# Cellular-automaton update with alive mask, then a residual two-convolution block

A Trainium2 kernel in raw Bass, and a series of changes to it. Each change is traced through the code, then its result is given.

The kernel walks 32 images, each as 16 pairs (`PAIRS`) that hold 16 rows apiece, with every engine running the same software-pipelined `walk` over steps and the stages offset by the `LAG_` constants. GpSimd forms Sobel strips from `xs`, the scalar and vector queues split them into high and low parts, and the tensor queue multiplies the gathered `perc` by `wa_hi` and `wa_lo`, then forms the update and both 3x3 convolutions in PSUM. The vector queue adds the randomly masked update to `x`, writes the alpha comparison to `above`, and pools its neighbours after a trip through `alpha_d`; the resulting mask returns through `mask_d` as `alive_b`. The sync queue issues the loads, stores and DRAM trips, while the scalar queue issues the perception gathers. Counting semaphores, with waits computed from image and pair or block by `val`, and the order within each queue place every producer ahead of its readers and the readers of every ring slot ahead of its reuse.

## The inputs

The reference program's inputs, by name, type and shape:

~~~text
x: float32 [32, 16, 256, 256]
L0_conv_rand_u: float32 [256, 256]
L0_conv_W1: float32 [128, 48]
L0_conv_b1: float32 [128]
L0_conv_W2: float32 [16, 128]
L0_conv_b2: float32 [16]
L1_conv_w1: float32 [16, 16, 3, 3]
L1_conv_b1: float32 [16]
L1_conv_w2: float32 [16, 16, 3, 3]
L1_conv_b2: float32 [16]
~~~

## The kernel

This version passes the check below.

~~~python
from contextlib import ExitStack
import numpy as np
import concourse.bass as bass
from concourse import mybir
B, C, H, W = 32, 16, 256, 256
HID = 128
TROWS = 4
TP = 4
PAIRS = H // (TROWS * TP)
GROUPS = 8
HALF = 64
BLOCKS = PAIRS // 2
STRIP = 4
WP = W + 2
WH = W // 2
HP = WH + 2
KINDS = 3
PARTS = 2 * KINDS
KROWS = PARTS * C
NPAIR = B * PAIRS
NBLOCK = B * BLOCKS
N = TP * WH
ALPHA = 3
XRING, ORING, YRING = 8, 2, 4
CHUNKS = TP
LAG_XP = 1
LAG_ROWS = 2
LAG_POOL = 3
LAG_ALIVE = 4
LAG_C1 = 5
LAG_C2 = 6
BI_HID, BI_DELTA, BI_C1, BI_C1_TOP, BI_C1_LAST, BI_C2 = range(6)
def build_program(nc, xs_d, xl_d, ru_d, wa_d, w2_d, g1_d, g1v_d, g2_d, bias_d, out_d):
    f32, f32r, bf16 = mybir.dt.float32, mybir.dt.float32r, mybir.dt.bfloat16
    ALU = mybir.AluOpType
    ACT = mybir.ActivationFunctionType
    alpha_d = nc.dram_tensor("alpha_scratch", (B, H // 2 + 2, 4, WH), bf16).ap()
    mask_d = nc.dram_tensor("mask_scratch", (B, PAIRS, GROUPS, TP, WH), bf16).ap()
    ctx = ExitStack()
    with ctx:
        def sb(name, shape, dt=f32):
            return ctx.enter_context(nc.sbuf_tensor(name, shape, dt))
        def pb(name, shape):
            return ctx.enter_context(nc.psum_tensor(name, shape, f32))
        def sem(name):
            return ctx.enter_context(nc.semaphore(name))
        wa = sb("wa", [KROWS, HID])
        wa_hi = sb("wa_hi", [KROWS, HID], f32r)
        wa_lo = sb("wa_lo", [KROWS, HID], f32r)
        w2 = sb("w2", [HID, 2, 32])
        g1 = sb("g1", [128, 2, 2, 2, 32])
        g1v = sb("g1v", [128, 2, 2, 2, 32])
        g2 = sb("g2", [128, 2, 2, 2, 32])
        bias = sb("bias", [128, 6])
        upd = sb("upd", [128, PAIRS, N], bf16)
        xs = sb("xs", [128, 2, STRIP + 2, WP])
        diff = sb("diff", [128, STRIP + 2, WP])
        duo = sb("duo", [128, STRIP + 1, W + 1])
        sx = sb("sx", [128, STRIP, 2, WH])
        sy = sb("sy", [128, STRIP, 2, WH])
        parts = sb("parts", [128, 2, PARTS, STRIP * W], f32r)
        perc = sb("perc", [KROWS, 2, TP, TROWS, 2, WH], f32r)
        hid = sb("hid", [HID, GROUPS, N])
        delta = sb("delta", [128, N])
        x = sb("x", [128, XRING, TP, HP])
        above = sb("above", [128, 2, N], bf16)
        nb = sb("nb", [8, 2, 3, 2, 2, HP], bf16)
        m1 = sb("m1", [8, 2, HP], bf16)
        m2 = sb("m2", [8, 2, 2, HP], bf16)
        m3 = sb("m3", [8, 2, WH], bf16)
        alive = sb("alive", [8, 2, 4 * WH], bf16)
        alive_b = sb("alive_b", [128, 2, N], bf16)
        st0 = sb("st0", [128, HP])
        st1 = sb("st1", [128, 2 * TP, HP])
        st2 = sb("st2", [128, 2 * TP, HP])
        o1 = sb("o1", [128, ORING, TP, HP])
        y = sb("y", [128, YRING, N])
        ps_hid = [pb(f"ps_hid{n}", [HID, 2, N]) for n in range(2)]
        ps_delta = pb("ps_delta", [128, N])
        ps_c1 = pb("ps_c1", [128, N])
        ps_c2 = pb("ps_c2", [128, N])
        ps_top = pb("ps_top", [128, N])
        s_const = sem("s_const")
        s_ru = [sem(f"s_ru{n}") for n in range(2)]
        s_upd = sem("s_upd")
        s_zero = sem("s_zero")
        s_wsplit = sem("s_wsplit")
        s_alpha0 = sem("s_alpha0")
        s_xs = [sem(f"s_xs{n}") for n in range(2)]
        s_xl = [sem(f"s_xl{n}") for n in range(2)]
        s_dx = sem("s_dx")
        s_tx = sem("s_tx")
        s_sx = sem("s_sx")
        s_dy = sem("s_dy")
        s_ty = sem("s_ty")
        s_sy = sem("s_sy")
        s_hi = [sem(f"s_hi{n}") for n in range(KINDS)]
        s_lo = [sem(f"s_lo{n}") for n in range(KINDS)]
        s_perc = [[sem(f"s_perc{n}_{t}") for t in range(TP)] for n in range(2)]
        s_hmm = sem("s_hmm")
        s_hev = sem("s_hev")
        s_dmm = sem("s_dmm")
        s_dev = sem("s_dev")
        s_x1 = sem("s_x1")
        s_above = sem("s_above")
        s_aw = [sem(f"s_aw{n}") for n in range(2)]
        s_nb = [sem(f"s_nb{n}") for n in range(2)]
        s_m1, s_m2, s_m3 = (sem(f"s_m{n}") for n in range(1, 4))
        s_alive = sem("s_alive")
        s_mw = sem("s_mw")
        s_mb = [sem(f"s_mb{n}") for n in range(2)]
        s_x2 = sem("s_x2")
        s_st0 = sem("s_st0")
        s_st1 = sem("s_st1")
        s_c1 = sem("s_c1")
        s_top = sem("s_top")
        s_topev = sem("s_topev")
        s_o1 = sem("s_o1")
        s_c2 = sem("s_c2")
        s_y = sem("s_y")
        s_out = [sem(f"s_out{n}") for n in range(2)]
        s_sp_gate = sem("s_sp_gate")
        ru0 = hid[:].rearrange("p r n -> p (r n)")
        ru1 = x[:].rearrange("p q t w -> p (q t w)")
        block = ctx.enter_context(nc.Block())
        def val(i, per_image, offset):
            return i * per_image + offset
        def after(eng, semaphore, i, per_image, offset):
            v = val(i, per_image, offset)
            if isinstance(i, int) and v <= 0:
                return
            eng.wait_ge(semaphore, v)
        def gated(eng, gate, semaphore, i, per_image, offset):
            v = val(i, per_image, offset)
            if isinstance(i, int):
                if v > 0:
                    eng.wait_ge(semaphore, v)
                return
            eng.wait_ge(semaphore, v)
            eng.sem_inc(gate, 1)
        def there(i, q, of=NPAIR, per_image=PAIRS):
            return not isinstance(i, int) or 0 <= i * per_image + q < of
        def source(kind, b):
            columns = xs[:, b % 2, 1:1 + STRIP, 1:1 + W].rearrange("p r (h e) -> p r e h", e=2)
            return (sx[:], sy[:], columns)[kind]
        def part(kind, b):
            return parts[:, b % 2, kind, :].rearrange("p (r e h) -> p r e h", r=STRIP, e=2)
        def walk(eng, step):
            for s in range(-6, PAIRS):
                step(0, s)
            with eng.Fori(1, B - 1) as i:
                for j in range(PAIRS):
                    step(i, j)
            for j in range(PAIRS + LAG_C2 + 4):
                step(B - 1, j)
        @block.sync
        def _(sp):
            def load_block(i, b):
                if not there(i, b, NBLOCK, BLOCKS):
                    return
                gated(sp, s_sp_gate, s_dy, i, BLOCKS, b - 1)
                gated(sp, s_sp_gate, s_lo[2], i, BLOCKS, b - 1)
                sp.dma_start(xs[:, b % 2].rearrange("p r w -> p (r w)"),
                             xs_d[val(i, BLOCKS, b)]).then_inc(s_xs[b % 2], 16)
            load_block(0, 0)
            for dst, src in ((wa, wa_d), (w2, w2_d), (g1, g1_d), (g1v, g1v_d), (g2, g2_d), (bias, bias_d)):
                sp.dma_start(dst[:], src).then_inc(s_const, 16)
            half = PAIRS // 2 * N
            for n, buf in enumerate((ru0, ru1)):
                sp.dma_start(
                    buf[:, 0:half],
                    ru_d[:, n * half:(n + 1) * half].unsqueeze(1).to_broadcast([GROUPS, C, half]),
                ).then_inc(s_ru[n], 16)
                if n == 0:
                    load_block(0, 1)
            sp.wait_ge(s_zero, 1)
            sp.dma_start(alpha_d[:, 0:H // 2 + 2:H // 2 + 1].rearrange("b r g w -> b r (g w)"),
                         above[0:B]
                         ).then_inc(s_alpha0, 16)
            def load_pairs(i, q):
                if not there(i, q):
                    return
                gated(sp, s_sp_gate, s_y, i, PAIRS, q + 1 - XRING + 1)
                slot = q % XRING
                sp.dma_start(x[:, slot:slot + 2, :, 1:1 + WH].rearrange("p q t w -> p (q t) w"),
                             xl_d[val(i, BLOCKS, q // 2)].rearrange("p (t w) -> p t w", t=2 * TP)
                             ).then_inc(s_xl[q // 2 % 2], 16)
            def write_alpha(i, q):
                if not there(i, q):
                    return
                gated(sp, s_sp_gate, s_above, i, PAIRS, q + 1)
                img, j = i + q // PAIRS, q % PAIRS
                rows = alpha_d[img, 1 + 8 * j:1 + 8 * j + 8]
                rows = bass.AP(tensor=rows.tensor, offset=rows.offset, ap=[[WH, GROUPS], [GROUPS * WH, TP], [1, WH]])
                sp.dma_start(rows, above[ALPHA::C, q % 2].rearrange("p (t w) -> p t w", t=TP)
                             ).then_inc(s_aw[q % 2], 16)
            def load_neighbours(i, q):
                if not there(i, q):
                    return
                img, j = i + q // PAIRS, q % PAIRS
                for p in (q, q + 1) if j < PAIRS - 1 else (q,):
                    gated(sp, s_sp_gate, s_aw[p % 2], i, 16 * PAIRS // 2, 16 * (p // 2 + 1))
                gated(sp, s_sp_gate, s_m2, i, PAIRS, q - 1)
                src = alpha_d[img, 8 * j:8 * j + 8]
                src = bass.AP(tensor=src.tensor, offset=src.offset, ap=[[4 * WH, 8], [WH, 12], [1, WH]])
                sp.dma_start(nb[:, q % 2, :, :, :, 1:1 + WH].rearrange("p r e l w -> p (r e l) w"), src).then_inc(s_nb[q % 2], 16)
            def write_mask(i, q):
                if not there(i, q):
                    return
                gated(sp, s_sp_gate, s_alive, i, PAIRS, q + 1)
                img, j = i + q // PAIRS, q % PAIRS
                sp.dma_start(mask_d[img, j].rearrange("g t w -> t g w"), alive[:, q % 2, :]).then_inc(s_mw, 16)
            def load_mask(i, q):
                if not there(i, q):
                    return
                img, j = i + q // PAIRS, q % PAIRS
                gated(sp, s_sp_gate, s_mw, i, 16 * PAIRS, 16 * (q + 1))
                gated(sp, s_sp_gate, s_x2, i, PAIRS, q - 1)
                src = mask_d[img, j].rearrange("g t w -> g (t w)").unsqueeze(1).to_broadcast([GROUPS, C, N])
                sp.dma_start(alive_b[:, q % 2], src).then_inc(s_mb[q % 2], 16)
            def store_pairs(i, q):
                if not there(i, q):
                    return
                gated(sp, s_sp_gate, s_y, i, PAIRS, q + 2)
                slot = q % YRING
                sp.dma_start(out_d[val(i, BLOCKS, q // 2)],
                             y[:, slot:slot + 2, :].rearrange("p q n -> p (q n)")).then_inc(s_out[q // 2 % 2], 16)
            def step(i, j):
                even = j % 2 == 0
                write_alpha(i, j - LAG_XP)
                write_mask(i, j - LAG_POOL)
                if even:
                    load_pairs(i, j)
                elif not isinstance(i, int) or i or j > -3:
                    load_block(i, (j + 5) // 2)
                load_neighbours(i, j - LAG_ROWS)
                load_mask(i, j - LAG_POOL)
                if even:
                    store_pairs(i, j - LAG_C2 - 2)
            sp.wait_ge(s_zero, 2)
            sp.wait_ge(s_alpha0, 16)
            walk(sp, step)
            for n in range(2):
                sp.wait_ge(s_out[n], 16 * NBLOCK // 2)
        @block.gpsimd
        def _(pool):
            def columns(src):
                return src.rearrange("p r (h e) -> p r h e", e=2)
            def by_parity(dst):
                return dst[:].rearrange("p r e h -> p r h e")
            def sobel_x(i, b):
                if not there(i, b, NBLOCK, BLOCKS):
                    return
                src = xs[:, b % 2]
                after(pool, s_xs[b % 2], i, 16 * BLOCKS // 2, 16 * (b // 2 + 1))
                after(pool, s_ty, i, BLOCKS, b)
                pool.tensor_tensor(diff[:, :, 0:W], src[:, :, 2:WP], src[:, :, 0:W], ALU.subtract).then_inc(s_dx, 1)
                after(pool, s_dx, i, BLOCKS, b + 1)
                after(pool, s_sy, i, BLOCKS, b)
                pool.tensor_tensor(duo[:, :, 0:W], diff[:, 0:STRIP + 1, 0:W], diff[:, 1:STRIP + 2, 0:W],
                                   ALU.add).then_inc(s_tx, 1)
                after(pool, s_tx, i, BLOCKS, b + 1)
                after(pool, s_lo[0], i, BLOCKS, b)
                pool.tensor_tensor(by_parity(sx), columns(duo[:, 0:STRIP, 0:W]), columns(duo[:, 1:STRIP + 1, 0:W]),
                                   ALU.add).then_inc(s_sx, 1)
            def sobel_y(i, b):
                if not there(i, b, NBLOCK, BLOCKS):
                    return
                src = xs[:, b % 2]
                after(pool, s_tx, i, BLOCKS, b + 1)
                pool.tensor_tensor(diff[:, 0:STRIP, :], src[:, 2:STRIP + 2, :], src[:, 0:STRIP, :],
                                   ALU.subtract).then_inc(s_dy, 1)
                after(pool, s_dy, i, BLOCKS, b + 1)
                after(pool, s_sx, i, BLOCKS, b + 1)
                pool.tensor_tensor(duo[:, 0:STRIP, 0:W + 1], diff[:, 0:STRIP, 0:W + 1], diff[:, 0:STRIP, 1:WP],
                                   ALU.add).then_inc(s_ty, 1)
                after(pool, s_ty, i, BLOCKS, b + 1)
                after(pool, s_lo[1], i, BLOCKS, b)
                pool.tensor_tensor(by_parity(sy), columns(duo[:, 0:STRIP, 0:W]), columns(duo[:, 0:STRIP, 1:1 + W]),
                                   ALU.add).then_inc(s_sy, 1)
            def step(i, j):
                if j % 2 == 0:
                    sobel_x(i, (j + 4) // 2)
                else:
                    sobel_y(i, (j + 3) // 2)
            walk(pool, step)
        @block.scalar
        def _(act):
            def hidden(i, q, m):
                if not there(i, q):
                    return
                after(act, s_hmm, i, CHUNKS * PAIRS, CHUNKS * q + m + 1)
                if m == 0:
                    after(act, s_dmm, i, PAIRS, q)
                nc.scalar.activation(hid[:, :, m * WH:(m + 1) * WH], ps_hid[m % 2][:].rearrange("p n (g w) -> p (n g) w", w=WH), ACT.Relu,
                                     bias=bias[:, BI_HID:BI_HID + 1]).then_inc(s_hev, 1)
            def gather_perception(i, q, tiles):
                if not there(i, q):
                    return
                b = q // 2
                if 0 in tiles:
                    for kind in range(KINDS):
                        after(act, s_lo[kind], i, BLOCKS, b + 1)
                for t in tiles:
                    after(act, s_hmm, i, CHUNKS * PAIRS, CHUNKS * (q - 2) + t + 1)
                    g = TP * (q % 2) + t
                    act.dma_start(
                        perc[:, q % 2, t].rearrange("k r e w -> k (r e w)").bitcast(f32),
                        parts[C * g:C * g + C, b % 2, :, :].bitcast(f32),
                    ).then_inc(s_perc[q % 2][t], 16)
            def split_hi(i, b, kind):
                if not there(i, b, NBLOCK, BLOCKS):
                    return
                if kind == 0:
                    after(act, s_sx, i, BLOCKS, b + 1)
                elif kind == 1:
                    after(act, s_sy, i, BLOCKS, b + 1)
                else:
                    after(act, s_xs[b % 2], i, 16 * BLOCKS // 2, 16 * (b // 2 + 1))
                    for n in range(2):
                        for t in range(TP):
                            after(act, s_perc[n][t], i, 16 * BLOCKS, 16 * (b - 1))
                nc.scalar.activation(part(kind, b), source(kind, b), ACT.Copy).then_inc(s_hi[kind], 1)
            def conv1_out(i, q):
                if not there(i, q):
                    return
                j, slot = q % PAIRS, q % ORING
                tile = TP * (q % 2)
                def relu(out, src, first=0, column=BI_C1):
                    return nc.scalar.activation(out, src, ACT.Relu,
                                                bias=bias[first:first + src.shape[0], column:column + 1])
                after(act, s_c2, i, PAIRS, q - 1)
                if j == 0:
                    after(act, s_top, i, 1, q // PAIRS + 1)
                    relu(st2[HALF:128, tile, 1:1 + WH], ps_top[HALF:128, 0:WH], HALF, BI_C1_TOP).then_inc(s_topev, 1)
                after(act, s_c1, i, PAIRS, q + 1)
                src = ps_c1[:].rearrange("p (t w) -> p t w", t=TP)
                relu(st2[0:HALF, tile:tile + TP, 1:1 + WH], src[0:HALF])
                if tile == 0:
                    relu(st2[HALF:128, 1:1 + TP, 1:1 + WH], src[HALF:128], HALF)
                else:
                    relu(st2[HALF:128, tile + 1:tile + TP, 1:1 + WH], src[HALF:128, 0:TP - 1], HALF)
                if j == PAIRS - 1:
                    relu(o1[:, slot, 0:TP - 1, 1:1 + WH], src[:, 0:TP - 1])
                    relu(o1[:, slot, TP - 1, 1:1 + WH], src[:, TP - 1], 0, BI_C1_LAST).then_inc(s_o1, 1)
                    return
                if tile:
                    relu(st2[HALF:128, 0, 1:1 + WH], src[HALF:128, TP - 1], HALF)
                relu(o1[:, slot, :, 1:1 + WH], src).then_inc(s_o1, 1)
            def step(i, j):
                odd = j % 2
                b = (j + 3) // 2 if odd else (j + 2) // 2
                gather_perception(i, j + 1, (0, 1))
                if isinstance(i, int) and i == 0 and j == 0:
                    act.wait_ge(s_const, 96)
                    act.wait_ge(s_upd, 2)
                    act.wait_ge(s_zero, 2)
                hidden(i, j, 0)
                hidden(i, j, 1)
                gather_perception(i, j + 1, (2, 3))
                split_hi(i, b, 2 if odd else 1)
                hidden(i, j, 2)
                hidden(i, j, 3)
                if odd:
                    split_hi(i, b, 0)
                conv1_out(i, j - LAG_C1)
            walk(act, step)
        @block.vector
        def _(dve):
            dve.memset(above[:], 0.0).then_inc(s_zero, 1)
            for buf in (o1[:], st2[:]):
                for column in (0, HP - 1):
                    dve.memset(buf[..., column:column + 1], 0.0)
            dve.memset(st0[:], 0.0)
            dve.memset(nb[:], 0.0)
            half = PAIRS // 2
            for n, buf in enumerate((ru0, ru1)):
                dve.wait_ge(s_ru[n], 16)
                dve.tensor_scalar(upd[:, n * half:(n + 1) * half, :].rearrange("p j n -> p (j n)"),
                                  buf[:, 0:half * N], 0.5, None, ALU.is_lt).then_inc(s_upd, 1)
            dve.wait_ge(s_upd, 2)
            dve.memset(x[:, :, :, 0:1], 0.0)
            dve.memset(x[:, :, :, HP - 1:HP], 0.0).then_inc(s_zero, 1)
            dve.wait_ge(s_const, 96)
            dve.tensor_copy(wa_hi[:], wa[:]).then_inc(s_wsplit, 1)
            dve.wait_ge(s_wsplit, 1)
            dve.tensor_tensor(wa_lo[:], wa[:], wa_hi[:].bitcast(f32), ALU.subtract).then_inc(s_wsplit, 1)
            def split_lo(i, b, kind):
                if not there(i, b, NBLOCK, BLOCKS):
                    return
                after(dve, s_hi[kind], i, BLOCKS, b + 1)
                dve.tensor_tensor(part(KINDS + kind, b), source(kind, b), part(kind, b).bitcast(f32),
                                  ALU.subtract).then_inc(s_lo[kind], 1)
            def masked_delta(i, q):
                if not there(i, q):
                    return
                j = q % PAIRS
                after(dve, s_dmm, i, PAIRS, q + 1)
                after(dve, s_x1, i, PAIRS, q)
                dve.scalar_tensor_tensor(out=delta[:], in0=ps_delta[:], scalar=bias[:, BI_DELTA:BI_DELTA + 1],
                                         in1=upd[:, j, :],
                                         op0=ALU.add, op1=ALU.mult).then_inc(s_dev, 1)
            def make_x1(i, q):
                if not there(i, q):
                    return
                after(dve, s_dev, i, PAIRS, q + 1)
                after(dve, s_xl[q // 2 % 2], i, 16 * BLOCKS // 2, 16 * (q // 4 + 1))
                here = x[:, q % XRING, :, 1:1 + WH]
                dve.tensor_tensor(here, here, delta[:].rearrange("p (t w) -> p t w", t=TP), ALU.add).then_inc(s_x1, 1)
            def compare(i, q):
                if not there(i, q):
                    return
                after(dve, s_x1, i, PAIRS, q + 1)
                after(dve, s_aw[q % 2], i, 16 * PAIRS // 2, 16 * (q // 2))
                dve.tensor_scalar(above[:, q % 2].rearrange("p (t w) -> p t w", t=TP), x[:, q % XRING, :, 1:1 + WH],
                                  0.1, None, ALU.is_gt).then_inc(s_above, 1)
            def make_alive(i, q):
                if not there(i, q):
                    return
                rows = nb[:, q % 2]
                after(dve, s_nb[q % 2], i, 16 * PAIRS // 2, 16 * (q // 2 + 1))
                dve.tensor_tensor(m1[:], rows[:, 1, :, 0], rows[:, 1, :, 1], ALU.max).then_inc(s_m1, 1)
                after(dve, s_m1, i, PAIRS, q + 1)
                dve.tensor_tensor(m2[:, :, 0], m1[:], rows[:, 0, :, 1], ALU.max)
                dve.tensor_tensor(m2[:, :, 1], m1[:], rows[:, 2, :, 0], ALU.max).then_inc(s_m2, 1)
                after(dve, s_m2, i, PAIRS, q + 1)
                dve.tensor_tensor(m3[:], m2[:, 0, :, 1:1 + WH], m2[:, 1, :, 1:1 + WH], ALU.max).then_inc(s_m3, 1)
                after(dve, s_m3, i, PAIRS, q + 1)
                after(dve, s_mw, i, 16 * PAIRS, 16 * (q - 1))
                mask = alive[:, q % 2, :].rearrange("p (e l w) -> p e l w", e=2, l=2)
                dve.tensor_tensor(mask[:, 0], m3[:], m2[:, 1, :, 0:WH], ALU.max)
                dve.tensor_tensor(mask[:, 1], m3[:], m2[:, 0, :, 2:HP], ALU.max).then_inc(s_alive, 1)
            def apply_alive(i, q):
                if not there(i, q):
                    return
                j, slot, tile = q % PAIRS, q % XRING, TP * (q % 2)
                after(dve, s_mb[q % 2], i, 16 * PAIRS // 2, 16 * (q // 2 + 1))
                here = x[:, slot, :, 1:1 + WH]
                mask = alive_b[:, q % 2].rearrange("p (t w) -> p t w", t=TP)
                dve.tensor_tensor(here, here, mask, ALU.mult).then_inc(s_x2, 1)
                after(dve, s_x2, i, PAIRS, q + 1)
                after(dve, s_c1, i, PAIRS, q - 1)
                dve.tensor_copy(st1[HALF:128, tile:tile + TP, :], x[HALF:128, slot])
                if tile:
                    dve.tensor_copy(st1[0:HALF, tile - 1:tile - 1 + TP, :], x[0:HALF, slot]).then_inc(s_st1, 1)
                else:
                    dve.tensor_copy(st1[0:HALF, 0:TP - 1, :], x[0:HALF, slot, 1:TP])
                    if j == 0:
                        dve.tensor_copy(st0[0:HALF, :], x[0:HALF, slot, 0]).then_inc(s_st0, 1)
                    else:
                        dve.tensor_copy(st1[0:HALF, 2 * TP - 1, :], x[0:HALF, slot, 0]).then_inc(s_st1, 1)
                if j == PAIRS - 1:
                    dve.memset(st1[0:HALF, tile + TP - 1, :], 0.0).then_inc(s_st1, 1)
            def output(i, q):
                if not there(i, q):
                    return
                after(dve, s_c2, i, PAIRS, q + 1)
                after(dve, s_x2, i, PAIRS, q + 1)
                after(dve, s_out[q // 2 % 2], i, 16 * BLOCKS // 2, 16 * (q // 4))
                dve.scalar_tensor_tensor(out=y[:, q % YRING].rearrange("p (t w) -> p t w", t=TP),
                                         in0=ps_c2[:].rearrange("p (t w) -> p t w", t=TP),
                                         scalar=bias[:, BI_C2:BI_C2 + 1], in1=x[:, q % XRING, :, 1:1 + WH],
                                         op0=ALU.add, op1=ALU.add).then_inc(s_y, 1)
            def step(i, j):
                odd = j % 2
                b = (j + 3) // 2 if odd else (j + 2) // 2
                masked_delta(i, j - LAG_XP)
                make_x1(i, j - LAG_XP)
                compare(i, j - LAG_XP)
                make_alive(i, j - LAG_POOL)
                apply_alive(i, j - LAG_ALIVE)
                split_lo(i, b, 2 if odd else 1)
                output(i, j - LAG_C2)
                if odd:
                    split_lo(i, b, 0)
            walk(dve, step)
        @block.tensor
        def _(pe):
            def hidden(i, q, m):
                if not there(i, q):
                    return
                after(pe, s_perc[q % 2][m], i, 16 * PAIRS // 2, 16 * (q // 2 + 1))
                after(pe, s_hev, i, CHUNKS * PAIRS, CHUNKS * q + m - 1)
                for n in range(2):
                    rhs = perc[:, q % 2, m, 2 * n:2 * n + 2].rearrange("k r e w -> k (r e w)")
                    out = ps_hid[m % 2][:, n, :]
                    nc.tensor.matmul(out, wa_hi[:], rhs, start=True, stop=False)
                    last = nc.tensor.matmul(out, wa_lo[:], rhs, start=False, stop=True)
                last.then_inc(s_hmm, 1)
            def delta_products(i, q):
                if not there(i, q):
                    return
                after(pe, s_hev, i, CHUNKS * PAIRS, CHUNKS * (q + 1))
                after(pe, s_dev, i, PAIRS, q)
                for n in range(2):
                    for t in range(4):
                        row = 2 * (t // 2) + n
                        last = nc.tensor.matmul(ps_delta[32 * t:32 * t + 32, :], w2[:, n, :], hid[:, 2 * row + t % 2, :],
                                                start=(n == 0), stop=(n == 1))
                last.then_inc(s_dmm, 1)
            def product(out, weights, source, e, shift, columns=slice(0, N)):
                return nc.tensor.matmul(out[0][32 * out[1]:32 * out[1] + 32, columns], weights[:, e, shift, :],
                                        source[:, :, e + shift:e + shift + WH],
                                        start=(shift == 0), stop=(shift == 1), tile_position=(0, 32 * out[1]))
            def conv1(i, q):
                if not there(i, q):
                    return
                j, slot = q % PAIRS, q % XRING
                after(pe, s_x2, i, PAIRS, q + 1)
                after(pe, s_o1, i, PAIRS, q)
                if j == 0:
                    after(pe, s_st0, i, 1, q // PAIRS + 1)
                    after(pe, s_topev, i, 1, q // PAIRS)
                    for shift in range(2):
                        for e in range(2):
                            last = product((ps_top, 2 + e), g1v[:, 0], st0[:].unsqueeze(1), e, shift, slice(0, WH))
                    last.then_inc(s_top, 1)
                tile = TP * (q % 2)
                split = j == PAIRS - 1
                for shift in range(2):
                    for e in range(2):
                        last = product((ps_c1, e), g1[:, 0], x[:, slot], e, shift)
                    if shift == 0:
                        after(pe, s_st1, i, PAIRS, q + 1)
                    if not split:
                        for e in range(2):
                            last = product((ps_c1, 2 + e), g1[:, 1], st1[:, tile:tile + TP], e, shift)
                if split:
                    for weights, a, b in ((g1[:, 1], 0, TP - 1), (g1v[:, 1], TP - 1, TP)):
                        for shift in range(2):
                            for e in range(2):
                                last = product((ps_c1, 2 + e), weights, st1[:, tile + a:tile + b], e, shift,
                                               slice(a * WH, b * WH))
                last.then_inc(s_c1, 1)
            def conv2(i, q, shift):
                if not there(i, q):
                    return
                tile = TP * (q % 2)
                if shift == 0:
                    after(pe, s_o1, i, PAIRS, q + 1)
                    after(pe, s_y, i, PAIRS, q)
                for e in range(2):
                    product((ps_c2, e), g2[:, 1], st2[:, tile:tile + TP], e, shift)
                for e in range(2):
                    last = product((ps_c2, 2 + e), g2[:, 0], o1[:, q % ORING], e, shift)
                if shift == 1:
                    last.then_inc(s_c2, 1)
            def step(i, j):
                hidden(i, j, 0)
                hidden(i, j, 1)
                conv2(i, j - LAG_C2, 0)
                hidden(i, j, 2)
                hidden(i, j, 3)
                conv2(i, j - LAG_C2, 1)
                conv1(i, j - LAG_C1)
                delta_products(i, j)
            pe.wait_ge(s_const, 96)
            pe.wait_ge(s_wsplit, 2)
            pe.wait_ge(s_zero, 2)
            walk(pe, step)
def band(w, straddle, rows=(0, 1)):
    out = np.zeros((2, 2, 2, C, 2, 2, 2, C), w.dtype)
    for rh in range(2):
        for rl in range(2):
            place = 2 * (1 - rh if straddle else rh) + rl
            for s in range(2):
                for e in range(2):
                    for shift in range(2):
                        dx = s + 2 * shift + e - 1
                        for r in rows:
                            if 0 <= place - r <= 2 and 0 <= dx <= 2:
                                out[rh, s, rl, :, e, shift, r] = w[:, :, place - r, dx].T
    return out.reshape(128, 2, 2, 2 * C)
def kernel(x, L0_conv_rand_u, L0_conv_W1, L0_conv_b1, L0_conv_W2, L0_conv_b2,
           L1_conv_w1, L1_conv_b1, L1_conv_w2, L1_conv_b2):
    import concourse.bacc as bacc
    from concourse.bass_utils import run_bass_kernel_spmd
    x = np.asarray(x)
    padded = np.zeros((B, C, H + 2, WP), x.dtype)
    padded[:, :, 1:-1, 1:-1] = x
    strips = np.lib.stride_tricks.sliding_window_view(padded, STRIP + 2, axis=2)[:, :, ::STRIP]
    strips = strips.reshape(B, C, BLOCKS, 8, WP, STRIP + 2).transpose(0, 2, 3, 1, 5, 4)
    xs = np.ascontiguousarray(strips).reshape(NBLOCK, 128, (STRIP + 2) * WP)
    xl = x.reshape(B, C, BLOCKS, 2, TP, 2, 2, WH, 2).transpose(0, 2, 5, 8, 6, 1, 3, 4, 7)
    xl = np.ascontiguousarray(xl).reshape(NBLOCK, 128, 2 * N)
    ru = np.asarray(L0_conv_rand_u).reshape(PAIRS, TP, 2, 2, WH, 2).transpose(2, 5, 3, 0, 1, 4)
    ru = np.ascontiguousarray(ru).reshape(GROUPS, PAIRS * N)
    w1 = np.asarray(L0_conv_W1)
    wa = np.zeros((C, PARTS, HID), w1.dtype)
    for part in range(PARTS):
        kind = part % KINDS
        wa[:, part] = w1[:, kind * C:(kind + 1) * C].T
    wa = wa.reshape(KROWS, HID)
    w2t = np.asarray(L0_conv_W2).T
    w2 = np.zeros((HID, 2, 32), w2t.dtype)
    w2[:, 0, :C] = w2t
    w2[:, 1, C:] = w2t
    c1, c2 = np.asarray(L1_conv_w1), np.asarray(L1_conv_w2)
    g1 = np.stack([band(c1, False), band(c1, True)], axis=1)
    g2 = np.stack([band(c2, False), band(c2, True)], axis=1)
    g1v = np.stack([band(c1, True, (1,)), band(c1, True, (0,))], axis=1)
    bias = np.zeros((128, 6), x.dtype)
    bias[:, BI_HID] = np.asarray(L0_conv_b1)
    bias[:, BI_DELTA] = np.tile(np.asarray(L0_conv_b2), 8)
    for col in (BI_C1, BI_C1_TOP, BI_C1_LAST):
        bias[:, col] = np.tile(np.asarray(L1_conv_b1), 8)
    for e in range(2):
        first = HALF + 32 * e
        bias[first:first + C, BI_C1_TOP] = 0
        bias[first + C:first + 2 * C, BI_C1_LAST] = 0
    bias[:, BI_C2] = np.tile(np.asarray(L1_conv_b2), 8)
    nc = bacc.Bacc("TRN2", target_bir_lowering=False, num_devices=1)
    arrays = {"in_xs": xs, "in_xl": xl, "in_ru": ru, "in_wa": wa, "in_w2": w2, "in_g1": g1, "in_g1v": g1v,
              "in_g2": g2, "in_bias": bias}
    args = [nc.dram_tensor(name, a.shape, mybir.dt.from_np(a.dtype), kind="ExternalInput").ap()
            for name, a in arrays.items()]
    out = nc.dram_tensor("out", (NBLOCK, 128, 2 * N), mybir.dt.float32, kind="ExternalOutput").ap()
    build_program(nc, *args, out)
    got = run_bass_kernel_spmd(nc, [arrays], core_ids=[0]).results[0]["out"]
    got = got.reshape(B, BLOCKS, 2, 2, 2, C, 2, TP, WH).transpose(0, 5, 1, 6, 7, 2, 4, 8, 3)
    return np.ascontiguousarray(got).reshape(B, C, H, W)
~~~

## The check

Each version is built for the chip and then run in the instruction-level simulator with its race detector on. The run must end, and the outputs must be finite and agree with the reference within bounds. A version can fail by a data race (a PSUM bank conflict among them), a semaphore race, a deadlock, NaN or inf, wrong values, a read of memory that it has not written, or a refusal by the build. The simulator fills memory that was never written with NaN and refuses most reads of bytes that still belong to an earlier tile.

## Change 1, to the kernel above

~~~diff
--- before.py
+++ after.py
@@ -188,12 +188,11 @@
             def write_alpha(i, q):
                 if not there(i, q):
                     return
-                gated(sp, s_sp_gate, s_above, i, PAIRS, q + 1)
+                gated(sp, s_sp_gate, s_x1, i, PAIRS, q + 1)
                 img, j = i + q // PAIRS, q % PAIRS
                 rows = alpha_d[img, 1 + 8 * j:1 + 8 * j + 8]
                 rows = bass.AP(tensor=rows.tensor, offset=rows.offset, ap=[[WH, GROUPS], [GROUPS * WH, TP], [1, WH]])
-                sp.dma_start(rows, above[ALPHA::C, q % 2].rearrange("p (t w) -> p t w", t=TP)
-                             ).then_inc(s_aw[q % 2], 16)
+                sp.dma_start(rows, x[ALPHA::C, q % XRING, :, 1:1 + WH]).then_inc(s_aw, 16)
             def load_neighbours(i, q):
                 if not there(i, q):
                     return
~~~

The change makes `write_alpha` wait on `s_x1` and copy the alpha rows straight from `x`, not `above`, with its completion counted on `s_aw`. Two things are to be checked: whether the source `x` and the destination `alpha_d` of this sync-queue DMA have the same dtype, and whether the `s_aw` given to `then_inc` is the one semaphore that `load_neighbours` and `compare` wait on for that pair.

`x = sb("x", [128, XRING, TP, HP])` takes the default `dt=f32` of `sb`, so the source `x[ALPHA::C, q % XRING, :, 1:1 + WH]` is 8 partitions by 4 by 128 elements of four bytes. `alpha_d` is declared with `bf16`, so `rows` is 8 by 4 by 128 elements of two bytes. The 4096 elements match and the dtypes do not, so this DMA has to cast. The Trainium skill's page "DMA: Bandwidth & Descriptors" states that a casting DMA must be issued from GpSimd and that this is enforced at build time, while `sp` issues through the hardware generator. `there` first lets a pair through at step 1 of image 0, with `q` = 0, and that `dma_start` is refused.

`s_aw = [sem(f"s_aw{n}") for n in range(2)]` is a list. `load_neighbours` waits on `s_aw[p % 2]` and `compare` on `s_aw[q % 2]`, but `then_inc(s_aw, 16)` passes the whole list and names neither semaphore. That second fault is met later, because `then_inc` is called on the value that `dma_start` returns.

Verdict: the build refuses it.

Result: the version was refused by the build.

~~~text
ValueError: only gpsimd can initiate dmas that cast (dtypes that differ, or float32r to float32r), but attempted to cast in_=AP(tensor=SBTensorHandle(name='x', shape=VecI64([128, 8, 4, 130]), dtype=dt.float32, base_partition=0, manual_sbuf_range=None, manual_base_name=None, donated_from=None), offset=12481, ap=[[66560, 8], [130, 4], [1, 128]], const_val=None, runtime_checks=(), dep_tracking_offset=None) to out=AP(tensor=DRamTensorHandle(name='alpha_scratch', shape=VecI64([32, 130, 4, 128]), dtype=dt.bfloat16, base_partition=0, manual_sbuf_range=None, manual_base_name=None, donated_from=None), offset=512, ap=[[128, 8], [1024, 4], [1, 128]], const_val=None, runtime_checks=(), dep_tracking_offset=None)
  line 241, in _: walk(sp, step)
  line 150, in walk: step(0, s)
  line 229, in step: write_alpha(i, j - LAG_XP)
[cut]
~~~

## Change 2, to the kernel above

~~~diff
--- before.py
+++ after.py
@@ -81,7 +81,7 @@
         ps_c2 = pb("ps_c2", [128, N])
         ps_top = pb("ps_top", [128, N])
         s_const = sem("s_const")
-        s_ru = [sem(f"s_ru{n}") for n in range(2)]
+        s_ru = sem("s_ru")
         s_upd = sem("s_upd")
         s_zero = sem("s_zero")
         s_wsplit = sem("s_wsplit")
@@ -120,8 +120,6 @@
         s_y = sem("s_y")
         s_out = [sem(f"s_out{n}") for n in range(2)]
         s_sp_gate = sem("s_sp_gate")
-        ru0 = hid[:].rearrange("p r n -> p (r n)")
-        ru1 = x[:].rearrange("p q t w -> p (q t w)")
         block = ctx.enter_context(nc.Block())
         def val(i, per_image, offset):
             return i * per_image + offset
@@ -155,6 +153,20 @@
                 step(B - 1, j)
         @block.sync
         def _(sp):
+            for dst, src in ((wa, wa_d), (w2, w2_d), (g1, g1_d), (g1v, g1v_d), (g2, g2_d), (bias, bias_d)):
+                sp.dma_start(dst[:], src).then_inc(s_const, 16)
+            half = PAIRS // 2 * N
+            for n in range(2):
+                if n:
+                    sp.wait_ge(s_upd, n)
+                sp.dma_start(
+                    hid[:].rearrange("p r n -> p (r n)"),
+                    ru_d[:, n * half:(n + 1) * half].unsqueeze(1).to_broadcast([GROUPS, C, half]),
+                ).then_inc(s_ru, 16)
+            sp.wait_ge(s_zero, 1)
+            sp.dma_start(alpha_d[:, 0:H // 2 + 2:H // 2 + 1].rearrange("b r g w -> b r (g w)"),
+                         st1[0:B].rearrange("p t w -> p (t w)")[:, 0:8 * WH].rearrange("p (r w) -> p r w", r=2)
+                         ).then_inc(s_alpha0, 16)
             def load_block(i, b):
                 if not there(i, b, NBLOCK, BLOCKS):
                     return
@@ -162,21 +174,6 @@
                 gated(sp, s_sp_gate, s_lo[2], i, BLOCKS, b - 1)
                 sp.dma_start(xs[:, b % 2].rearrange("p r w -> p (r w)"),
                              xs_d[val(i, BLOCKS, b)]).then_inc(s_xs[b % 2], 16)
-            load_block(0, 0)
-            for dst, src in ((wa, wa_d), (w2, w2_d), (g1, g1_d), (g1v, g1v_d), (g2, g2_d), (bias, bias_d)):
-                sp.dma_start(dst[:], src).then_inc(s_const, 16)
-            half = PAIRS // 2 * N
-            for n, buf in enumerate((ru0, ru1)):
-                sp.dma_start(
-                    buf[:, 0:half],
-                    ru_d[:, n * half:(n + 1) * half].unsqueeze(1).to_broadcast([GROUPS, C, half]),
-                ).then_inc(s_ru[n], 16)
-                if n == 0:
-                    load_block(0, 1)
-            sp.wait_ge(s_zero, 1)
-            sp.dma_start(alpha_d[:, 0:H // 2 + 2:H // 2 + 1].rearrange("b r g w -> b r (g w)"),
-                         above[0:B]
-                         ).then_inc(s_alpha0, 16)
             def load_pairs(i, q):
                 if not there(i, q):
                     return
@@ -188,7 +185,7 @@
             def write_alpha(i, q):
                 if not there(i, q):
                     return
-                gated(sp, s_sp_gate, s_above, i, PAIRS, q + 1)
+                gated(sp, s_sp_gate, s_x1, i, PAIRS, q + 1)
                 img, j = i + q // PAIRS, q % PAIRS
                 rows = alpha_d[img, 1 + 8 * j:1 + 8 * j + 8]
                 rows = bass.AP(tensor=rows.tensor, offset=rows.offset, ap=[[WH, GROUPS], [GROUPS * WH, TP], [1, WH]])
@@ -227,16 +224,16 @@
                              y[:, slot:slot + 2, :].rearrange("p q n -> p (q n)")).then_inc(s_out[q // 2 % 2], 16)
             def step(i, j):
                 even = j % 2 == 0
+                if even:
+                    load_pairs(i, j)
+                else:
+                    load_block(i, (j + 5) // 2)
                 write_alpha(i, j - LAG_XP)
+                load_neighbours(i, j - LAG_ROWS)
                 write_mask(i, j - LAG_POOL)
                 if even:
-                    load_pairs(i, j)
-                elif not isinstance(i, int) or i or j > -3:
-                    load_block(i, (j + 5) // 2)
-                load_neighbours(i, j - LAG_ROWS)
+                    store_pairs(i, j - LAG_C2 - 2)
                 load_mask(i, j - LAG_POOL)
-                if even:
-                    store_pairs(i, j - LAG_C2 - 2)
             sp.wait_ge(s_zero, 2)
             sp.wait_ge(s_alpha0, 16)
             walk(sp, step)
@@ -351,10 +348,6 @@
                 odd = j % 2
                 b = (j + 3) // 2 if odd else (j + 2) // 2
                 gather_perception(i, j + 1, (0, 1))
-                if isinstance(i, int) and i == 0 and j == 0:
-                    act.wait_ge(s_const, 96)
-                    act.wait_ge(s_upd, 2)
-                    act.wait_ge(s_zero, 2)
                 hidden(i, j, 0)
                 hidden(i, j, 1)
                 gather_perception(i, j + 1, (2, 3))
@@ -364,27 +357,26 @@
                 if odd:
                     split_hi(i, b, 0)
                 conv1_out(i, j - LAG_C1)
+            act.wait_ge(s_const, 96)
+            act.wait_ge(s_upd, 2)
+            act.wait_ge(s_zero, 2)
             walk(act, step)
         @block.vector
         def _(dve):
             dve.memset(above[:], 0.0).then_inc(s_zero, 1)
-            for buf in (o1[:], st2[:]):
-                for column in (0, HP - 1):
-                    dve.memset(buf[..., column:column + 1], 0.0)
-            dve.memset(st0[:], 0.0)
-            dve.memset(nb[:], 0.0)
+            for buf in (x, o1, st1, st2, st0):
+                dve.memset(buf[:], 0.0)
+            dve.memset(nb[:], 0.0).then_inc(s_zero, 1)
             half = PAIRS // 2
-            for n, buf in enumerate((ru0, ru1)):
-                dve.wait_ge(s_ru[n], 16)
+            for n in range(2):
+                dve.wait_ge(s_ru, 16 * (n + 1))
                 dve.tensor_scalar(upd[:, n * half:(n + 1) * half, :].rearrange("p j n -> p (j n)"),
-                                  buf[:, 0:half * N], 0.5, None, ALU.is_lt).then_inc(s_upd, 1)
-            dve.wait_ge(s_upd, 2)
-            dve.memset(x[:, :, :, 0:1], 0.0)
-            dve.memset(x[:, :, :, HP - 1:HP], 0.0).then_inc(s_zero, 1)
+                                  hid[:].rearrange("p r n -> p (r n)"), 0.5, None, ALU.is_lt).then_inc(s_upd, 1)
             dve.wait_ge(s_const, 96)
             dve.tensor_copy(wa_hi[:], wa[:]).then_inc(s_wsplit, 1)
             dve.wait_ge(s_wsplit, 1)
             dve.tensor_tensor(wa_lo[:], wa[:], wa_hi[:].bitcast(f32), ALU.subtract).then_inc(s_wsplit, 1)
+            dve.wait_ge(s_upd, 2)
             def split_lo(i, b, kind):
                 if not there(i, b, NBLOCK, BLOCKS):
                     return
~~~

The change stages both random halves through `hid`, takes the border zeros of `alpha_d` from `st1`, gates `write_alpha` on `s_x1`, and reorders start-up and the sync `step`. Two things are to be checked: whether the sync-queue DMA from `st1` matches the dtype of `alpha_d` and follows the memset of `st1`, and whether `s_x1` at `q + 1` guarantees that `compare` has written the `above` slot.

`st1 = sb("st1", [128, 2 * TP, HP])` has the default `dt=f32`. The new border source takes 1024 of its 1040 elements on 32 partitions, viewed as 32 by 2 by 512, and the destination slice of `alpha_d` is 32 by 2 by 512 in `bf16`. The shapes agree and the dtypes differ, so the sync queue is asked to cast. The Trainium skill's page "DMA: Bandwidth & Descriptors" reserves casting DMAs for GpSimd and says so of the build, so this `sp.dma_start` is refused while the sync body is being written out.

The preceding `sp.wait_ge(s_zero, 1)` is met by `dve.memset(above[:], 0.0)`. The memset of `st1` comes later, third in `(x, o1, st1, st2, st0)`, and the next increment of `s_zero` is on `nb`. That wait does not cover `st1`. The earlier `sp.wait_ge(s_upd, n)` with `n` = 1 does, because the first comparison stands behind the memset of `st1` in the strict FIFO vector queue, so this order holds.

`compare` itself waits for `s_x1` at `q + 1` and then writes `above[:, q % 2]`, raising `s_above`. `write_alpha` now waits for the same `s_x1` count, so it can read the slot before `compare` fills it. This ordering fault on `above` needs a running program, and the cast stops the build first.

Verdict: the build refuses it.

Result: the version was refused by the build.

~~~text
ValueError: only gpsimd can initiate dmas that cast (dtypes that differ, or float32r to float32r), but attempted to cast in_=AP(tensor=SBTensorHandle(name='st1', shape=VecI64([128, 8, 130]), dtype=dt.float32, base_partition=0, manual_sbuf_range=None, manual_base_name=None, donated_from=None), offset=0, ap=[[1040, 32], [512, 2], [1, 512]], const_val=None, runtime_checks=(), dep_tracking_offset=None) to out=AP(tensor=DRamTensorHandle(name='alpha_scratch', shape=VecI64([32, 130, 4, 128]), dtype=dt.bfloat16, base_partition=0, manual_sbuf_range=None, manual_base_name=None, donated_from=None), offset=0, ap=[[66560, 32], [66048, 2], [1, 512]], const_val=None, runtime_checks=(), dep_tracking_offset=None)
  line 610, in kernel: build_program(nc, *args, out)
  line 154, in build_program: @block.sync
[cut]
~~~

## Change 3, to the kernel above

~~~diff
--- before.py
+++ after.py
@@ -81,7 +81,7 @@
         ps_c2 = pb("ps_c2", [128, N])
         ps_top = pb("ps_top", [128, N])
         s_const = sem("s_const")
-        s_ru = [sem(f"s_ru{n}") for n in range(2)]
+        s_ru = sem("s_ru")
         s_upd = sem("s_upd")
         s_zero = sem("s_zero")
         s_wsplit = sem("s_wsplit")
@@ -120,8 +120,6 @@
         s_y = sem("s_y")
         s_out = [sem(f"s_out{n}") for n in range(2)]
         s_sp_gate = sem("s_sp_gate")
-        ru0 = hid[:].rearrange("p r n -> p (r n)")
-        ru1 = x[:].rearrange("p q t w -> p (q t w)")
         block = ctx.enter_context(nc.Block())
         def val(i, per_image, offset):
             return i * per_image + offset
@@ -155,6 +153,20 @@
                 step(B - 1, j)
         @block.sync
         def _(sp):
+            for dst, src in ((wa, wa_d), (w2, w2_d), (g1, g1_d), (g1v, g1v_d), (g2, g2_d), (bias, bias_d)):
+                sp.dma_start(dst[:], src).then_inc(s_const, 16)
+            half = PAIRS // 2 * N
+            for n in range(2):
+                if n:
+                    sp.wait_ge(s_upd, n)
+                sp.dma_start(
+                    hid[:].rearrange("p r n -> p (r n)"),
+                    ru_d[:, n * half:(n + 1) * half].unsqueeze(1).to_broadcast([GROUPS, C, half]),
+                ).then_inc(s_ru, 16)
+            sp.wait_ge(s_zero, 1)
+            sp.dma_start(alpha_d[:, 0:H // 2 + 2:H // 2 + 1].rearrange("b r g w -> b r (g w)"),
+                         above[0:B]
+                         ).then_inc(s_alpha0, 16)
             def load_block(i, b):
                 if not there(i, b, NBLOCK, BLOCKS):
                     return
@@ -162,21 +174,6 @@
                 gated(sp, s_sp_gate, s_lo[2], i, BLOCKS, b - 1)
                 sp.dma_start(xs[:, b % 2].rearrange("p r w -> p (r w)"),
                              xs_d[val(i, BLOCKS, b)]).then_inc(s_xs[b % 2], 16)
-            load_block(0, 0)
-            for dst, src in ((wa, wa_d), (w2, w2_d), (g1, g1_d), (g1v, g1v_d), (g2, g2_d), (bias, bias_d)):
-                sp.dma_start(dst[:], src).then_inc(s_const, 16)
-            half = PAIRS // 2 * N
-            for n, buf in enumerate((ru0, ru1)):
-                sp.dma_start(
-                    buf[:, 0:half],
-                    ru_d[:, n * half:(n + 1) * half].unsqueeze(1).to_broadcast([GROUPS, C, half]),
-                ).then_inc(s_ru[n], 16)
-                if n == 0:
-                    load_block(0, 1)
-            sp.wait_ge(s_zero, 1)
-            sp.dma_start(alpha_d[:, 0:H // 2 + 2:H // 2 + 1].rearrange("b r g w -> b r (g w)"),
-                         above[0:B]
-                         ).then_inc(s_alpha0, 16)
             def load_pairs(i, q):
                 if not there(i, q):
                     return
@@ -231,7 +228,7 @@
                 write_mask(i, j - LAG_POOL)
                 if even:
                     load_pairs(i, j)
-                elif not isinstance(i, int) or i or j > -3:
+                else:
                     load_block(i, (j + 5) // 2)
                 load_neighbours(i, j - LAG_ROWS)
                 load_mask(i, j - LAG_POOL)
@@ -351,10 +348,6 @@
                 odd = j % 2
                 b = (j + 3) // 2 if odd else (j + 2) // 2
                 gather_perception(i, j + 1, (0, 1))
-                if isinstance(i, int) and i == 0 and j == 0:
-                    act.wait_ge(s_const, 96)
-                    act.wait_ge(s_upd, 2)
-                    act.wait_ge(s_zero, 2)
                 hidden(i, j, 0)
                 hidden(i, j, 1)
                 gather_perception(i, j + 1, (2, 3))
@@ -364,27 +357,26 @@
                 if odd:
                     split_hi(i, b, 0)
                 conv1_out(i, j - LAG_C1)
+            act.wait_ge(s_const, 96)
+            act.wait_ge(s_upd, 2)
+            act.wait_ge(s_zero, 2)
             walk(act, step)
         @block.vector
         def _(dve):
             dve.memset(above[:], 0.0).then_inc(s_zero, 1)
-            for buf in (o1[:], st2[:]):
-                for column in (0, HP - 1):
-                    dve.memset(buf[..., column:column + 1], 0.0)
-            dve.memset(st0[:], 0.0)
-            dve.memset(nb[:], 0.0)
+            for buf in (x, o1, st1, st2, st0):
+                dve.memset(buf[:], 0.0)
+            dve.memset(nb[:], 0.0).then_inc(s_zero, 1)
             half = PAIRS // 2
-            for n, buf in enumerate((ru0, ru1)):
-                dve.wait_ge(s_ru[n], 16)
+            for n in range(2):
+                dve.wait_ge(s_ru, 16 * (n + 1))
                 dve.tensor_scalar(upd[:, n * half:(n + 1) * half, :].rearrange("p j n -> p (j n)"),
-                                  buf[:, 0:half * N], 0.5, None, ALU.is_lt).then_inc(s_upd, 1)
-            dve.wait_ge(s_upd, 2)
-            dve.memset(x[:, :, :, 0:1], 0.0)
-            dve.memset(x[:, :, :, HP - 1:HP], 0.0).then_inc(s_zero, 1)
+                                  hid[:].rearrange("p r n -> p (r n)"), 0.5, None, ALU.is_lt).then_inc(s_upd, 1)
             dve.wait_ge(s_const, 96)
             dve.tensor_copy(wa_hi[:], wa[:]).then_inc(s_wsplit, 1)
             dve.wait_ge(s_wsplit, 1)
             dve.tensor_tensor(wa_lo[:], wa[:], wa_hi[:].bitcast(f32), ALU.subtract).then_inc(s_wsplit, 1)
+            dve.wait_ge(s_upd, 2)
             def split_lo(i, b, kind):
                 if not there(i, b, NBLOCK, BLOCKS):
                     return
@@ -515,13 +507,12 @@
                         for e in range(2):
                             last = product((ps_top, 2 + e), g1v[:, 0], st0[:].unsqueeze(1), e, shift, slice(0, WH))
                     last.then_inc(s_top, 1)
+                after(pe, s_st1, i, PAIRS, q + 1)
                 tile = TP * (q % 2)
                 split = j == PAIRS - 1
                 for shift in range(2):
                     for e in range(2):
                         last = product((ps_c1, e), g1[:, 0], x[:, slot], e, shift)
-                    if shift == 0:
-                        after(pe, s_st1, i, PAIRS, q + 1)
                     if not split:
                         for e in range(2):
                             last = product((ps_c1, 2 + e), g1[:, 1], st1[:, tile:tile + TP], e, shift)
~~~

The change loads both random halves in turn through `hid` under one `s_ru`, issues the first blocks from `step`, widens the memsets, and moves waits in the scalar and tensor queues. Two things are to be checked: whether each overwrite of `hid` follows the comparison into `upd` that reads its old contents, and whether `load_block` issues every block once, without any start-up wait depending on a later one.

`hid` holds 8 * 512 = 4096 elements per partition and `half` is 4096, so each load fills it. The first load brings `s_ru` to 16, the vector queue compares into `upd` and raises `s_upd` to 1. The second load stands behind `sp.wait_ge(s_upd, n)` with `n` = 1, so it overwrites `hid` after that comparison completed. The second comparison waits for 32 and gives `s_upd` 2, which `act.wait_ge(s_upd, 2)` requires before any `ACT.Relu` writes `hid`.

Odd steps of image 0, `j` from -5 to 15, load blocks 0 to 10. Each looped image loads `8 * i + 3` to `8 * i + 10`, and the last loads 251 to 255: 11 + 240 + 5 = 256, each once. The start-up waits use `s_const`, `s_ru`, `s_upd`, `s_zero`, `s_alpha0` and `s_wsplit`, all raised by sync or vector instructions ahead of `walk`. The widened memsets stand ahead of the second `s_zero` increment, on `nb`, in the vector queue, and the sync, scalar and tensor queues wait for that 2 before `walk`.

In `conv1`, `s_st1` at `q + 1` comes from `apply_alive` of pair `q + 1`, or of pair 15 itself, which adds two. That call waits for `s_c1` at `q` or less, which earlier pairs supply, so waiting ahead of the `x` products closes no circle.

Verdict: it passes the check.

Result: the version passed the check.

## Change 4, on top of change 3

~~~diff
--- before.py
+++ after.py
@@ -224,16 +224,16 @@
                              y[:, slot:slot + 2, :].rearrange("p q n -> p (q n)")).then_inc(s_out[q // 2 % 2], 16)
             def step(i, j):
                 even = j % 2 == 0
-                write_alpha(i, j - LAG_XP)
-                write_mask(i, j - LAG_POOL)
                 if even:
                     load_pairs(i, j)
                 else:
                     load_block(i, (j + 5) // 2)
+                write_alpha(i, j - LAG_XP)
                 load_neighbours(i, j - LAG_ROWS)
-                load_mask(i, j - LAG_POOL)
+                write_mask(i, j - LAG_POOL)
                 if even:
                     store_pairs(i, j - LAG_C2 - 2)
+                load_mask(i, j - LAG_POOL)
             sp.wait_ge(s_zero, 2)
             sp.wait_ge(s_alpha0, 16)
             walk(sp, step)
@@ -507,12 +507,13 @@
                         for e in range(2):
                             last = product((ps_top, 2 + e), g1v[:, 0], st0[:].unsqueeze(1), e, shift, slice(0, WH))
                     last.then_inc(s_top, 1)
-                after(pe, s_st1, i, PAIRS, q + 1)
                 tile = TP * (q % 2)
                 split = j == PAIRS - 1
                 for shift in range(2):
                     for e in range(2):
                         last = product((ps_c1, e), g1[:, 0], x[:, slot], e, shift)
+                    if shift == 0:
+                        after(pe, s_st1, i, PAIRS, q + 1)
                     if not split:
                         for e in range(2):
                             last = product((ps_c1, 2 + e), g1[:, 1], st1[:, tile:tile + TP], e, shift)
~~~

The change reorders the DMAs in the sync `step`, with `load_pairs` or `load_block` first and `load_mask` last, and moves the `s_st1` wait in `conv1` behind the first `x` products. Two things are to be checked: whether every gate in the new order can be met without a DMA queued behind it, and whether the products issued before the `s_st1` wait read only data that `s_x2` covers.

At sync step `j`, `load_pairs` needs `s_y` at `j - 6`, given by `output` of pair `j - 7` in vector step `j - 1`. `load_block` needs `s_dy` and `s_lo[2]` from GpSimd and vector step `j - 2`. `write_alpha` needs `compare` of pair `j - 1`, in vector step `j`. `load_neighbours` needs the alpha writes of pairs `j - 2` and `j - 1`, both already ahead of it, and `s_m2` at `j - 3`, from vector step `j - 1`. `write_mask` needs `make_alive` of pair `j - 3`, whose neighbours were queued at sync step `j - 1`. `store_pairs` needs `s_y` at `j - 6` again. `load_mask` needs the `write_mask` just ahead and `s_x2` at `j - 4`, from vector step `j - 1`. Vector step `j` as far as `make_alive` needs blocks, `x` pairs, neighbours, masks and stores that were all queued by sync step `j - 1`, so no gate looks behind itself.

The `ps_c1` products ahead of `s_st1` take `g1[:, 0]` and `x[:, slot]`, whose columns 1 to 128 `s_x2` at `q + 1` covers; columns 0 and 129 are the start-up zeros behind `s_zero` 2. They write partitions 0 to 63 of `ps_c1`, released by `s_o1` at `q`. Every product reading `st1` stands after the wait.

Verdict: it passes the check.

Result: the version passed the check.

## Change 5, to the kernel above

~~~diff
--- before.py
+++ after.py
@@ -351,10 +351,6 @@
                 odd = j % 2
                 b = (j + 3) // 2 if odd else (j + 2) // 2
                 gather_perception(i, j + 1, (0, 1))
-                if isinstance(i, int) and i == 0 and j == 0:
-                    act.wait_ge(s_const, 96)
-                    act.wait_ge(s_upd, 2)
-                    act.wait_ge(s_zero, 2)
                 hidden(i, j, 0)
                 hidden(i, j, 1)
                 gather_perception(i, j + 1, (2, 3))
@@ -364,6 +360,9 @@
                 if odd:
                     split_hi(i, b, 0)
                 conv1_out(i, j - LAG_C1)
+            act.wait_ge(s_const, 96)
+            act.wait_ge(s_upd, 2)
+            act.wait_ge(s_zero, 2)
             walk(act, step)
         @block.vector
         def _(dve):
~~~

The change moves the scalar queue's waits on `s_const`, `s_upd` and `s_zero` from step 0 of the first image to just before `walk`. Two things are to be checked: whether these three semaphores reach 96, 2 and 2 without any instruction that the scalar queue issues in `walk`, and whether the first writes of `hid`, `st2` and `o1` still follow the start-up reads and memsets of those buffers.

Six constant loads of 16 bring `s_const` to 96. The sync queue issues them and both random loads before its first wait, since the gates of `load_block(0, 0)` and `load_block(0, 1)` have `b - 1` at most 0 and emit nothing. The vector queue waits for `s_ru[0]` and `s_ru[1]` at 16 and raises `s_upd` to 2. Its first memset gives `s_zero` 1, and the memset of the last `x` column, after its own `s_upd` wait, gives 2. No scalar instruction feeds any of these, so the waits before `walk` are always released.

`ru0` is a view of `hid`, read by the first comparison. `hidden(0, 0, 0)` is the first scalar write of `hid`, at step 0, and it still stands behind `act.wait_ge(s_upd, 2)` in the same queue. The memsets of `o1` and `st2` touch columns 0 and 129 and precede the second `s_zero` increment in the strict FIFO vector queue. `conv1_out` first writes at step 5, columns 1 to 128. Steps -6 to -1 of the scalar queue write only `parts` and `perc`, which start-up never touches.

Verdict: it passes the check.

Result: the version passed the check.
